# A change to a kernel

A Trainium2 kernel in Tile. Each change is traced through the code before it is run; then its result is given, and at the end why.

## The inputs

From the reference program:

~~~python
kernel_name = 'mk_flamingo_gated_d2_seqx_r4_202b23'
~~~

The reference program's inputs, by name, type and shape:

~~~text
x: float32 [16, 256, 256]
ctx_1024: float32 [16, 77, 256]
fside_BxSxS2_0: float32 [16, 256, 77]
mask_BxSxS2_ik1: int32 [16, 256, 77]
g_xattn: float32 [2]
g_ffn: float32 [2]
L0_xattn_ln1_g: float32 [256]
L0_xattn_ln1_b: float32 [256]
L0_xattn_ln2_g: float32 [256]
L0_xattn_ln2_b: float32 [256]
L0_xattn_Wq: float32 [256, 1024]
L0_xattn_Wkv: float32 [256, 2048]
L0_xattn_Wo: float32 [1024, 256]
L0_ffn_router_w: float32 [8, 256]
L0_ffn_expert_weights: float32 [8, 256, 256]
L1_xattn_wq_k: float32 [256, 256]
L1_xattn_wq_b: float32 [256]
L1_xattn_wk_k: float32 [256, 256]
L1_xattn_wk_b: float32 [256]
L1_xattn_wv_k: float32 [256, 256]
L1_xattn_wv_b: float32 [256]
L1_xattn_wo_k: float32 [256, 256]
L1_xattn_wo_b: float32 [256]
L1_ffn_Wq: float32 [256, 512]
L1_ffn_Wk: float32 [256, 512]
L1_ffn_Wv: float32 [256, 512]
L1_ffn_Wqa: float32 [256, 64]
L1_ffn_Wqb: float32 [64, 512]
L1_ffn_Wka: float32 [256, 64]
L1_ffn_Wkb: float32 [64, 512]
L1_ffn_Wg1a: float32 [256, 16]
L1_ffn_Wg1b: float32 [16, 512]
L1_ffn_bg1: float32 [512]
L1_ffn_Wg2a: float32 [256, 16]
L1_ffn_Wg2b: float32 [16, 512]
L1_ffn_bg2: float32 [512]
L1_ffn_We: float32 [256, 4]
L1_ffn_Wga: float32 [256, 64]
L1_ffn_Wgb: float32 [64, 512]
L1_ffn_norm_w: float32 [64]
L1_ffn_Wo: float32 [512, 256]
~~~

## The kernel

This version passes the check below. Parts that the changes do not touch are left out, as marked.

~~~python
from contextlib import ExitStack
import numpy as np
import concourse.bass as bass
import concourse.tile as tile
from concourse import mybir
from concourse._compat import with_exitstack
from concourse.masks import make_identity
F32 = mybir.dt.float32
I32 = mybir.dt.int32
AF = mybir.ActivationFunctionType
ALU = mybir.AluOpType
AX = mybir.AxisListType
PSUM = bass.MemoryType.PSUM
P = 128
B, S, D = 16, 256, 256
# ... lines 16 to 26 left out
    def __init__(self, tc, engine, tied=True):
        self.tc, self.engine, self.tied = tc, engine, tied
# ... lines 29 to 33 left out
def flamingo_kernel(tc: tile.TileContext, t, out):
    nc = tc.nc
    with tc.tile_pool(name="flag", bufs=1) as fp:
        check = {n: fp.tile(shape, F32, tag=n, name=n) for n, shape in (
            ("esum", [P, 2 * S]), ("rsum", [P, S]), ("most", [P, 2 * B]), ("uneven", [P, B]),
            ("gates", [P, 2 * B]), ("second", [P, 16]), ("logs", [P, 2 * B]),
# ... lines 40 to 48 left out
def layers(ctx: ExitStack, tc: tile.TileContext, t, out, check):
# ... lines 50 to 63 left out
    def load_w(name, rows, cols, pool=cp):
        w = pool.tile([P, rows // P, cols], F32, tag=name, name=name)
        src = t[name].rearrange("(k p) f -> p k f", p=P)
        step = min(rows // P, max(1, (1 << 20) // (P * cols * 4)))
        for k in range(0, rows // P, step):
            nc.sync.dma_start(out=w[:, k:k + step, :], in_=src[:, k:k + step, :])
# ... lines 70 to 112 left out
        before, offs = (ws1.tile(shape, F32, tag=n, name=n) for n, shape in (
            ("before", [P, 5, 32]), ("offs", [P, 2, 2, 8])))
# ... lines 115 to 123 left out
    ident = const("ident", [P, P])
    make_identity(nc, ident)
# ... lines 126 to 139 left out
    def layernorm(dst, src, p, n):
# ... lines 141 to 143 left out
        for i in range(n):
            dve3.bn_stats(bst[:p, i, :], src[:, i, :])
            dve3.bn_aggr(mv[:p, i, :], bst[:p, i, :])
        rsqrt_eps(rstd[:p, :n], mv[:p, :n, 1], 1.0, n, p)
        for i in range(n):
            dve3.tensor_scalar(dst[:, i, :], src[:, i, :], mv[:p, i, 0:1], rstd[:p, i:i + 1],
                                    ALU.subtract, ALU.mult)
    def moments(src, p=P, n=2, by_act=False):
# ... lines 152 to 154 left out
        for i in range(n):
            dve.bn_stats(bst[:p, i, :], src[:, i, :])
# ... lines 157 to 168 left out
    def normed(dst, src, mv, rs, p=P, n=2):
        for i in range(n):
            act.activation(dst[:, i, :], src[:, i, :], AF.Identity, bias=rs[:p, 1, i:i + 1],
# ... lines 172 to 177 left out
    def softmax_last(pool, tag, src, shape):
        a = shape[1]
        mx = st.tile([P, a], F32, tag=tag + "mx", name=tag + "mx")
        dve3.tensor_reduce(mx, src, AX.X, ALU.max)
        e = pool.tile(shape, F32, tag=tag, name=tag)
        dve3.tensor_tensor(e, src, bc(mx, shape, 2), ALU.subtract)
# ... lines 184 to 200 left out
    NK, KC = S + S2, 111
    def stage0():
        with ExitStack() as sx:
# ... lines 204 to 208 left out
            def bank(name):
                return pss.tile([P, 512], F32, tag="ps", name=name)
# ... lines 211 to 218 left out
            def keys_values(b):
                kvT[b] = w2.tile([P, 2, NK], F32, tag="kvT", name="kvT")
                for k in range(2):
                    ps = bank("tr")
                    for i in range(2):
                        nc.tensor.transpose(ps[:, i * P:(i + 1) * P], xn[b][:, i, k * P:(k + 1) * P], ident)
                    nc.tensor.transpose(ps[:, S:NK], cn[b][:, 0, k * P:(k + 1) * P], ident[:S2, :S2])
# ... lines 226 to 269 left out
            def values(b, m, i, p, den):
# ... lines 271 to 273 left out
                for j in range(2):
                    ps = bank("pT")
                    for c in range(3):
                        nc.tensor.transpose(ps[:KC, c * P:(c + 1) * P], p[:, j, c * KC:(c + 1) * KC], ident)
                    src = ps[:KC, :3 * P].rearrange("p (c q) -> p c q", c=3)
                    if j == 0:
                        nc.scalar.copy(pT[:, j], src)
                    else:
                        nc.vector.tensor_copy(pT[:, j], src)
# ... lines 283 to 291 left out
            def project(b):
                for i in range(2):
                    oT = w2.tile([P, 8, P], F32, tag="oT", name="oT")
                    for h in range(2):
                        ps = bank("oT")
                        for m in range(4):
                            nc.tensor.transpose(ps[:, m * P:(m + 1) * P],
                                                o[b][:, i, (4 * h + m) * P:(4 * h + m + 1) * P], ident)
# ... lines 300 to 325 left out
    class Route:
# ... lines 327 to 335 left out
        def norm(self, b):
            self.xn[b] = ws1.tile([P, 2, D], F32, tag=f"rxn{b % 2}", name="rxn")
            normed(self.xn[b], xs[b], *self.mv.pop(b))
        def turn(self, b, bank, portion=None):
# ... lines 340 to 347 left out
            for k in range(2):
                for i in range(2):
                    pe.transpose(ps[:, (2 * k + i) * P:(2 * k + i + 1) * P], xn[:, i, k * P:(k + 1) * P], ident)
            act.copy(xnT, ps.rearrange("p (k s) -> p k s", k=2))
        def logits(self, b, bank):
            ps, xnT = bank("rt"), self.xnT.pop(b)
# ... lines 354 to 362 left out
        def exps(self, b):
            z = self.ps.pop(b)[:, :, :8]
# ... lines 365 to 385 left out
        def weigh(self, b):
            (h1, h2), (m2, den) = self.hs[b], self.m2.pop(b)
# ... lines 388 to 404 left out
        def weighted(self, b):
            if b < 0:
                return []
            w, add, xn = self.e.pop(b), self.add.pop(b), self.xn.pop(b)
# ... lines 409 to 423 left out
        def place(self, b):
            (_, h1, h2), ps, count = self.hs.pop(b), self.ps.pop(b), check["rows"][:, b // 8]
            base = st.tile([P, 2, 2, 8], F32, tag="base", name="base")
            at = st.tile([P, 2, 2, 2, 8], F32, tag="at", name="at")
            row = st.tile([P, 2, 2, 2], F32, tag="row", name="row")
# ... lines 429 to 443 left out
        def next_gather(self):
            if not self.gathers:
                return
            b, i, k = self.gathers.pop(0)
# ... lines 448 to 463 left out
    def stage0_fast():
        with ExitStack() as sx:
# ... lines 466 to 469 left out
                return pairs.tile([P, 2, 512], F32, tag="ps", name=name)
            def bank(name):
                return pair(name)[:, 0, :]
# ... lines 473 to 486 left out
            def normed_y(b):
                y[b] = w1.tile([P, 2, D], F32, tag="y", name="y")
                normed(y[b], xs[b], *mvs.pop((b, "x")))
            def normed_all(b):
                xn[b] = w1.tile([P, 2, D], F32, tag="xn", name="xn")
                normed(xn[b], y.pop(b), *mvs.pop((b, "y")))
                if b in c_new:
                    n = c_count(c_new[b])
                    cn[b] = w1.tile([P, 1, D], F32, tag="cn", name="cn")
                    normed(cn[b][:n], cs[b][:n].unsqueeze(1), *mvs.pop((b, "c")), n, 1)
            def turn(b):
# ... lines 498 to 501 left out
                for k in range(2):
                    ps = both[:, k, :]
                    for i in range(2):
                        pe.transpose(ps[:, i * P:(i + 1) * P], xn[b][:, i, k * P:(k + 1) * P], ident)
                    if n:
                        pe.transpose(ps[:, S:S + n], cn[b][:n, 0, k * P:(k + 1) * P], ident[:n, :n])
# ... lines 508 to 528 left out
            def all_values(b, turns=lambda *a: None, between=()):
# ... lines 530 to 546 left out
                for c in range(2):
# ... lines 548 to 552 left out
                    if between:
                        between.pop(0)()
# ... lines 555 to 569 left out
            def scores(b, g):
                x_qk = qk.pop((b, g))
# ... lines 572 to 639 left out
            def warm(src, n):
                ps = bank("warm")
                for _ in range(n):
                    pe.matmul(ps[:, :D], ones, src, start=True, stop=True)
# ... lines 644 to 714 left out
            return pss.tile([P, 512], F32, tag="ps", name=name)
# ... lines 716 to 722 left out
    def w3_load(name, shape, src=None):
        x = c3(name, shape)
        src = t[src or name]
        weights.append((x, src if len(src.shape) == len(shape) else src.rearrange("(k p) f -> p k f", p=P)))
# ... lines 727 to 735 left out
    def load_weights(n):
        for x, src in weights[:n]:
            nc.sync.dma_start(out=x, in_=src)
# ... lines 739 to 741 left out
    def normed_T(pool, bank, xn):
        xnT = pool.tile([P, 2, S], F32, tag="xnT", name="xnT")
        ps = bank("tr")
        for k in range(2):
            for i in range(2):
                nc.tensor.transpose(ps[:, (2 * k + i) * P:(2 * k + i + 1) * P], xn[:, i, k * P:(k + 1) * P], ident)
        nc.scalar.copy(xnT, ps.rearrange("p (k s) -> p k s", k=2))
        return xnT
    def stage1():
        with ExitStack() as sx:
# ... lines 752 to 754 left out
            def bank(name):
                return pss.tile([P, 512], F32, tag="ps", name=name)
            def route(b):
# ... lines 758 to 760 left out
                ps = bank("rt")
# ... lines 762 to 805 left out
    def stage2():
        with ExitStack() as sx:
# ... lines 808 to 811 left out
            def bank(name):
                return pss.tile([P, 512], F32, tag="ps", name=name)
            def prepare(b):
# ... lines 815 to 825 left out
                for k in range(2):
                    nc.tensor.transpose(ps[:, k * S2:(k + 1) * S2], cs[b][:, k * P:(k + 1) * P], ident[:S2, :S2])
# ... lines 828 to 873 left out
            def values(b, i, pg, den, v):
                pT = w2.tile([S2, 16, P], F32, tag="pT", name="pT")
                for g in range(4):
                    ps = bank("pT")
                    for j in range(4):
                        nc.tensor.transpose(ps[:S2, j * P:(j + 1) * P], pg[:, 4 * g + j, :], ident)
                    src = ps[:S2, :].rearrange("p (j q) -> p j q", j=4)
                    if g == 3:
                        nc.vector.tensor_copy(pT[:, 4 * g:4 * g + 4, :], src)
                    else:
                        nc.scalar.copy(pT[:, 4 * g:4 * g + 4, :], src)
# ... lines 885 to 893 left out
                for k in range(2):
                    nc.tensor.transpose(ps[:, k * P:(k + 1) * P], o[:, k * P:(k + 1) * P], ident)
# ... lines 896 to 915 left out
    def stage1_fast(keep, prep, bank):
        with ExitStack() as sx:
# ... lines 918 to 923 left out
                return psx.tile([P, 512], F32, tag="ps", name=name)
# ... lines 925 to 935 left out
            def mask(b):
                mk = mks.pop(b)
# ... lines 938 to 974 left out
            def turned(u):
                x, _, e, lo, hi = place_of(u)
                ps = own_bank("xT")
                for i in range(lo, hi):
                    for k in range(2):
                        pe.transpose(ps[:, (2 * (i - lo) + k) * P:(2 * (i - lo) + k + 1) * P],
                                     xin[x][:, i, k * P:(k + 1) * P], ident)
# ... lines 982 to 984 left out
            def expert(u):
                x, half, e, lo, hi = place_of(u)
                ps, xt = own_bank("ex"), xT.pop(u)
# ... lines 988 to 997 left out
            last = B - 1
            half = 8 * per
            def weighted():
                for x in route.weighted(last):
                    x()
            weighted = []
            def weigh_rows(n):
                if n == 0:
                    weighted.extend(route.weighted(last))
                weighted[n]()
            steps = {0: [(route.ranks, last - 1, bank)], 1: [(route.place, last - 1), (route.stats, last)],
                     3: [(route.norm, last)], 5: [(route.turn, last, bank)], 6: [(route.logits, last, bank)],
                     7: [(route.exps, last)], 8: [(route.choose, last)], 9: [(route.weigh, last)],
                     10: [(route.ranks, last, bank), (weigh_rows, 0)], 11: [(weigh_rows, 1), (route.place, last)],
# ... lines 1012 to 1015 left out
            for n in range(4):
                steps.setdefault(2 + n, []).append((route.scatter, last - 1, n))
                steps.setdefault(13 + n, []).append((route.scatter, last, n))
# ... lines 1019 to 1044 left out
    class Prepare:
# ... lines 1046 to 1054 left out
        def norm(self, b):
            self.xn[b] = self.pool.tile([P, 2, D], F32, tag="xn", name="xn")
            normed(self.xn[b], xs[b], *self.mv.pop(b))
# ... lines 1058 to 1062 left out
        def turn(self, b):
            x, ps = self.xn.pop(b), self.bank("tr")
            xnT = self.xnT[b] = self.pool.tile([P, 2, S], F32, tag="xnT", name="xnT")
            for k in range(2):
                for i in range(2):
                    pe.transpose(ps[:, (2 * k + i) * P:(2 * k + i + 1) * P], x[:, i, k * P:(k + 1) * P], ident)
            act.copy(xnT, ps.rearrange("p (k s) -> p k s", k=2))
        def queries(self, b):
            xnT, ps = self.xnT.pop(b), self.bank("q")
# ... lines 1072 to 1078 left out
    def stage2_fast(prep, bank, begin):
        with ExitStack() as sx:
# ... lines 1081 to 1091 left out
            def scores(b, c):
# ... lines 1093 to 1101 left out
                if c == 0:
                    gpx[b] = bank("gpx")
                    act.copy(gpx[b][:S2, :S], gps.pop(b))
# ... lines 1105 to 1109 left out
            def values(b, c):
# ... lines 1111 to 1114 left out
                for lo, x in ((0, pgs.pop((b, c))), (S, es.pop((b, c)))):
# ... lines 1116 to 1124 left out
            def outputs(b, c):
                ps, rd = ods.pop((b, c))
# ... lines 1127 to 1130 left out
            def project(b):
                ps, x = bank("proj"), oT.pop(b)
# ... lines 1133 to 1176 left out
    def stage3():
        with ExitStack() as sx:
# ... lines 1179 to 1181 left out
            def bank(name):
                return pss.tile([P, 512], F32, tag="ps", name=name)
            def tokens(i):
                return slice(i * P, (i + 1) * P)
            def prepare(b):
# ... lines 1187 to 1189 left out
                low = w2.tile([P, 2, S], F32, tag="low", name="low")
                for c in range(2):
                    ps = bank("low")
# ... lines 1193 to 1195 left out
                    if c == 0:
                        nc.vector.tensor_copy(low[:, c, :], ps[:, :S])
                    else:
                        nc.vector.tensor_scalar(low[:, c, :], ps[:, :S], vec[:, V_ONE:V_ONE + 1], None, ALU.add)
                ps = bank("rt")
                for i in range(2):
                    for k in range(2):
                        nc.tensor.matmul(ps[:, 4 * i:4 * i + 4], xnT[:, k, tokens(i)], we3[:, k, :],
# ... lines 1204 to 1210 left out
                for i in range(2):
                    nc.tensor.transpose(ps[:4, i * P:(i + 1) * P], hot[:, i, :], ident)
                    nc.tensor.transpose(ps[:4, (2 + i) * P:(3 + i) * P], rw[:, i, :], ident)
# ... lines 1214 to 1216 left out
                for i in range(2):
                    nc.tensor.matmul(same[:, tokens(i)], hT[:, 0, tokens(i)], hT[:, 0, tokens(i)],
# ... lines 1219 to 1232 left out
                for i in range(2):
                    ps = bank("v")
                    for k in range(2):
                        nc.tensor.matmul(ps, xnT[:, k, tokens(i)], wv3[:, k, :], start=k == 0, stop=k == 1)
                    nc.scalar.copy(v[:, i, :], ps)
                    ps = bank("k2")
                    nc.tensor.matmul(ps, low[64:P, 0, tokens(i)], lbk[64:P, :], start=True, stop=True)
# ... lines 1240 to 1251 left out
                    for n, (lo, hi) in enumerate(((64, 81), (96, 113), (0, 64))):
                        ps = bank("z")
                        nc.tensor.matmul(ps, low[lo:hi, 1, tokens(i)], lbg[lo:hi, :], start=True, stop=True)
# ... lines 1255 to 1264 left out
                return b, xnT, low, em, am, v, k2, gk, gw, o
            def factors(m, n, xnT, low, em, k2, gk):
# ... lines 1267 to 1273 left out
                else:
                    for i in range(2):
                        nc.tensor.transpose(kq[:, tokens(i)], k2[:, i, cols], ident)
                    nc.tensor.matmul(kq[:, S:], lbk[:64, cols], low[:64, 0, :], start=True, stop=True)
# ... lines 1278 to 1321 left out
            def finish(b, gw, o):
# ... lines 1323 to 1332 left out
                for i in range(2):
                    ps = bank("oT")
                    for m in range(4):
                        nc.tensor.transpose(ps[:, m * P:(m + 1) * P], o[:, i, m * P:(m + 1) * P], ident)
# ... lines 1337 to 1346 left out
            for u in range(B):
                b, xnT, low, em, am, v, k2, gk, gw, o = ahead
                ready, done = None, []
                for m in range(4):
                    for n in range(2):
                        f = factors(m, n, xnT, low, em, k2, gk)
                        if ready is not None:
                            done.append(products(*ready, am))
                        ready = f
                        if len(done) == 2:
                            values(m - 1, *done, v, o)
                            done = []
                    if m == 0 and ended is not None:
                        finish(*ended)
                    if m == 1 and b + 1 < B:
                        ahead = prepare(b + 1)
                done.append(products(*ready, am))
                values(3, *done, v, o)
                ended = b, gw, o
            finish(*ended)
    def stage3_fast(early_bank):
        with ExitStack() as sx:
            w0 = w1 = sx.enter_context(tc.tile_pool(name="f3w0", bufs=1, side="right", reuse_waits="tile"))
            pss = None
            def of(b):
                return w1 if b % 2 else w0
            def bank(name):
                return pss.tile([P, 512], F32, tag="ps", name=name) if pss else early_bank(name)
            def tokens(i):
                return slice(i * P, (i + 1) * P)
            def matmul(*a, **k):
                tc.keep_in_program_order(nc.tensor.matmul(*a, **k))
            def transpose(*a):
                tc.keep_in_program_order(nc.tensor.transpose(*a))
            halves = w1.tile([P, P], F32, tag="halves", name="halves")
            nc.sync.dma_start(out=halves, in_=t["halves"])
            lbg2 = w1.tile([P, 512], F32, tag="lbg2", name="lbg2")
            nc.sync.dma_start(out=lbg2[:64], in_=t["lbg"][64:P, :])
            nc.sync.dma_start(out=lbg2[64:], in_=t["lbg"][:64, :])
            low2 = w1.tile([64, P], F32, tag="low2", name="low2")
            wo = w1.tile([P, 4, D], F32, tag="wo", name="wo")
            hots = [w1.tile([P, 2, 4], F32, tag=f"hot{n}", name=f"hot{n}") for n in range(2)]
            xn, xnT, low, lg, hT, em, am, lowd = {}, {}, {}, {}, {}, {}, {}, {}
            v, gw, u_, oT = {}, {}, {}, {}
            mvs = {}
            def bias(b):
                pool.tensor_tensor(xs[b], xs[b], bc(gbo, [P, 2, D], 1), ALU.add)
            def stats(b):
                mvs[b] = moments(xs[b])
            def norm(b):
                x = xn[b] = w0.tile([P, 2, D], F32, tag="xn", name="xn")
                mv, rs = mvs.pop(b)
                for i in range(2):
                    dve.tensor_scalar(x[:, i, :], xs[b][:, i, :], mv[:, i, 0:1], rs[:, 0, i:i + 1],
                                      ALU.subtract, ALU.mult)
            def norm_ahead(b):
                xn[b] = w0.tile([P, 2, D], F32, tag="xn", name="xn")
                normed(xn[b], xs[b], *mvs.pop(b))
            def turn(b):
                xnT[b] = of(b).tile([P, 2, S], F32, tag="xnT", name="xnT")
                ps = bank("tr")
                for k in range(2):
                    for i in range(2):
                        transpose(ps[:, (2 * k + i) * P:(2 * k + i + 1) * P], xn[b][:, i, k * P:(k + 1) * P], ident)
                act3.copy(xnT[b], ps.rearrange("p (k s) -> p k s", k=2))
            def turn_ahead(b):
                xnT[b] = of(b).tile([P, 2, S], F32, tag="xnT", name="xnT")
                turned_squares(xnT[b], xn[b], range(16))
            def lows(b):
                low[b] = of(b).tile([P, 2, S], F32, tag="low", name="low")
                ps = bank("low")
                for c in range(2):
                    for k in range(2):
                        matmul(ps[:, c * S:(c + 1) * S], la[:, k, c * P:(c + 1) * P], xnT[b][:, k, :],
                                         start=k == 0, stop=k == 1)
                dve3.tensor_copy(low[b][:, 0, :], ps[:, :S])
                dve3.tensor_scalar(low[b][:, 1, :], ps[:, S:], vec[:, V_ONE:V_ONE + 1], None, ALU.add)
                lowd[b] = of(b).tile([P, S], F32, tag="lowd", name="lowd")
                nc.sync.dma_start(out=lowd[b][64:], in_=low[b][:64, 1, :])
                if b > 0:
                    for r in range(0, 64, 32):
# ... lines 1428 to 1443 stand in the diff
                dve.reciprocal(den, den)
            def route(b):
                e, shape = e_.pop(b), [P, 2, 4]
                dve.tensor_tensor(e, e, bc(den_.pop(b), shape, 2), ALU.mult)
                m, q, c = (st.tile(x, F32, tag=n, name=n) for n, x in (("em", [P, 2]), ("eq", shape), ("ec", [P, 2])))
                dve.tensor_reduce(m, e, AX.X, ALU.max)
                first = bc(prio[:, 4:], shape, 1)
                dve.tensor_tensor(q, e, bc(m, shape, 2), ALU.is_equal)
                dve.tensor_tensor(q, q, first, ALU.mult)
                dve.tensor_reduce(c, q, AX.X, ALU.max)
                dve.tensor_tensor(q, q, bc(c, shape, 2), ALU.is_equal)
                dve.tensor_tensor(hots[b % 2], q, e, ALU.mult)
            def gates(b, i):
                if i == 0:
                    lg[b] = of(b).tile([P, 2, 2, 512], F32, tag="lg", name="lg")
                for n, (lo, hi) in enumerate(((64, 81), (96, 113))):
                    ps = bank("z")
                    matmul(ps, low[b][lo:hi, 1, tokens(i)], lbg[lo:hi, :], start=True, stop=True)
                    act3.activation(lg[b][:, i, n, :], ps, AF.Exp, scale=-1.0)
            def all_gates(b):
                lg[b] = of(b).tile([P, 2, 2, 512], F32, tag="lg", name="lg")
                two = psa.tile([P, 2, 512], F32, tag="sc", name="sc")
                one = [bank("z"), bank("z")]
                for i in range(2):
                    for n, (lo, hi) in enumerate(((0, 17), (32, 49))):
                        x, w = (low2[lo:hi, :], lbg2[lo:hi, :]) if i else (low[b][64 + lo:64 + hi, 1, tokens(0)],
                                                                         lbg[64 + lo:64 + hi, :])
                        matmul(two[:, n, :] if i else one[n], x, w, start=True, stop=True)
                act3.activation(lg[b][:, 0, 0, :], one[0], AF.Exp, scale=-1.0)
                act3.activation(lg[b][:, 1], two, AF.Exp, scale=-1.0)
                z_[b, "z"] = one[1]
            def gates_end(b):
                act3.activation(lg[b][:, 0, 1, :], z_.pop((b, "z")), AF.Exp, scale=-1.0)
            def gate_logs(b, i):
                act3.activation(lg[b][:, i], lg[b][:, i], AF.Ln, bias=1.0)
            def steepest(b, i):
                dve3.tensor_reduce(check["gates"][:, 2 * b + i:2 * b + i + 1],
                                        lg[b][:, i].rearrange("p n f -> p (n f)"), AX.X, ALU.max)
            def turn_hot(b):
                ps = bank("hT")
                for i in range(2):
                    transpose(ps[:4, tokens(i)], hots[b % 2][:, i, :], ident)
                z_[b, "hot"] = ps
            def turned_hot(b):
                hT[b] = of(b).tile([4, S], F32, tag="hT", name="hT")
                dve3.tensor_copy(hT[b], z_.pop((b, "hot"))[:4, :S])
            def pairs(b):
                x, both = hT.pop(b), bank("both")
                matmul(both[:, 0:S], x[:, :P], x, start=True, stop=True)
                matmul(both[:, S:3 * P], x[:, P:], x[:, P:], start=True, stop=True)
                em[b] = of(b).tile([P, 2, P], F32, tag="em", name="em")
                dve3.scalar_tensor_tensor(em[b], both.rearrange("p (i s) -> p i s", i=2)[:, :, :P], 0.0, dmask,
                                          ALU.is_gt, ALU.mult)
                am[b] = of(b).tile([P, 384], F32, tag="am", name="am")
                dve3.tensor_tensor(am[b], both[:, :384], amask, ALU.mult)
            def vals(b):
                v[b] = of(b).tile([P, 2, 512], F32, tag="v", name="v")
                for i in range(2):
                    ps = bank("v")
                    for k in range(2):
                        matmul(ps, xnT[b][:, k, tokens(i)], wv3[:, k, :], start=k == 0, stop=k == 1)
                    act3.copy(v[b][:, i, :], ps)
            def outgates(b):
                gw[b] = w2.tile([P, 4, S], F32, tag="gw", name="gw")
                two = [bank("zg"), bank("zg")]
                for i in range(2):
                    for h, (w, x) in enumerate(((lbg[0:64], low[b][0:64, 1, :]), (lbg2[64:], lowd[b][64:]))):
                        m = 2 * i + h
                        matmul(two[h][:, i * S:(i + 1) * S], w[:, m * P:(m + 1) * P], x, start=True, stop=True)
                for h, ps in enumerate(two):
                    e, zs = (w2.tile([P, 512], F32, tag=n, name=n) for n in ("eg", "zs"))
                    act3.activation(e, ps, AF.Exp, scale=-1.0)
                    act3.copy(zs, ps)
                    z_[b, h] = zs, e
            def outgates_end(b, h):
                zs, e = z_.pop((b, h))
                act3.activation(e, e, AF.Ln, bias=1.0)
                act3.activation(e, e, AF.Exp, scale=-1.0)
                pool3.tensor_tensor(gw[b][:, h::2, :], *(x.rearrange("p (m s) -> p m s", m=2) for x in (zs, e)), ALU.mult)
            def place(p):
                b, m = p // 4, p % 4
                return b, m, slice(m * P, (m + 1) * P)
            ee, kq, gq, gz, e2, fq, fk, rd, at, o = {}, {}, {}, {}, {}, {}, {}, {}, {}, {}
            def keys_queries(p):
                b, m, cols = place(p)
                kq[p] = psu.tile([P, 512], F32, tag="kq", name="kq")
                for w, lo in ((wk3, 0), (wq3, S)):
                    for k in range(2):
                        matmul(kq[p][:, lo:lo + S], w[:, k, cols], xnT[b][:, k, :],
                                         start=k == 0, stop=k == 1)
            def decays(p):
                b, m, cols = place(p)
                gq[p] = psu.tile([P, 512], F32, tag="gq", name="gq")
                gz[p] = psu.tile([P, 512], F32, tag="gz", name="gz")
                for n, (ps, mask) in enumerate(((gq[p], dmask), (gz[p], em[b]))):
                    for i in range(2):
                        matmul(ps[:, tokens(i)], lg[b][:, i, n, cols], mask[:, i, :], start=True, stop=True)
                    ee[p, n] = w2.tile([P, 2, S], F32, tag=f"ee{n}", name=f"ee{n}")
                    act3.activation(ee[p, n][:, 0, :], ps[:, :S], AF.Exp)
                    act3.activation(ee[p, n][:, 1, :], ps[:, :S], AF.Exp, scale=-1.0)
            def second(p):
                b, m, cols = place(p)
                matmul(gq[p][:, S:], lbk[:64, cols], low[b][:64, 0, :], start=True, stop=True)
                if b + (m > 0) < B:
                    keys_ahead(*((b + 1, m - 1) if m else (b, 3)), gz[p][:, S:])
                gz.pop(p)
            def keys_ahead(b, m, ps):
                if b not in e2:
                    e2[b] = w2.tile([P, 4, S], F32, tag="e2", name="e2")
                matmul(ps, lbk[64:P, m * P:(m + 1) * P], low[b][64:P, 0, :], start=True, stop=True)
                act3.activation(e2[b][:, m, :], ps, AF.Exp)
            def shares(b):
                ps = bank("den")
                x = e2[b].rearrange("p m (i q t) -> p (m i) q t", i=2, q=4)
                for q in range(4):
                    matmul(ps[32 * q:32 * q + 32, :S], halves[:, 48:80], x[:, :, q, :], start=True, stop=True)
                z_[b, "den"] = ps
            def shares_end(b):
                ps = z_.pop((b, "den"))
                den = w2.tile([P, 8, 32], F32, tag="dens", name="dens")
                dve3.transpose(den.rearrange("p x j -> p (x j)"), ps[:, :S])
                rd[b] = st.tile([P, 8, 2], F32, tag="kden", name="kden")
                flat = rd[b].rearrange("p x j -> p (x j)")
                most = check["second"].rearrange("p (x j) -> p x j", j=2)
                dve3.tensor_tensor(most, most, den[:, :, 0::16], ALU.max)
                dve3.reciprocal(rd[b], den[:, :, 0::16])
                pool3.tensor_tensor(check["rsum"][:, :16], check["rsum"][:, :16], flat, ALU.add)
            def factors(p):
                fk[p, 0] = w2.tile([P, 2, S], F32, tag="f0", name="f0")
                dve3.tensor_tensor(fk[p, 0], kq.pop(p).rearrange("p (w s) -> p w s", w=2), ee.pop((p, 0)),
                                        ALU.mult)
                fq[p, 0] = fk[p, 0][:, 1, :]
                fk[p, 0] = fk[p, 0][:, 0, :]
            def factors_second(p):
                e = ee.pop((p, 1))
                fk[p, 1] = w2.tile([P, S], F32, tag="k1", name="k1")
                b, m, _ = place(p)
                pool3.tensor_tensor(fk[p, 1], e2[b][:, m, :], e[:, 0, :], ALU.mult)
                fq[p, 1] = w2.tile([P, S], F32, tag="q1", name="q1")
                dve3.tensor_tensor(fq[p, 1], gq.pop(p)[:, S:], e[:, 1, :], ALU.mult)
            def products(p, n):
# ... lines 1585 to 1590 stand in the diff
                        matmul(ps[:, j, lo + i * P:hi + i * P], k[r, tokens(i)], q[r, lo:hi],
                                         start=True, stop=True)
                z_[p, n, "sc"] = ps
            def masked(p, n):
                b, m, cols = place(p)
                ps = z_.pop((p, n, "sc"))
                a = w2.tile([P, 2, 384], F32, tag=f"at{n}", name=f"at{n}")
                if n == 0:
                    at[p] = a
                    dve3.tensor_tensor(a, ps[:, :, :384], bc(amask, [P, 2, 384], 1), ALU.mult)
                else:
                    r = rd[b][:, 2 * m:2 * m + 2, :]
                    for lo, hi, i in ((0, S, 0), (S, 3 * P, 1)):
                        for j in range(2):
                            dve3.scalar_tensor_tensor(a[:, j, lo:hi], ps[:, j, lo:hi], r[:, i, j:j + 1],
                                                           am[b][:, lo:hi], ALU.mult, ALU.mult)
                    if p == last - 1:
                        at[p] = a
                        return
                    pool3.tensor_tensor(at[p], at[p], a, ALU.add)
            def values(p, first=True, end=True):
                b, m, cols = place(p)
                if m % 2 == 0:
                    o[b, m // 2] = psu.tile([P, 512], F32, tag="o", name="o")
                ps, a = o[b, m // 2], at[p] if not end else at.pop(p)
                base = m % 2 * S
                for i, (lo, hi, to) in enumerate(((0, S, base), (S, 3 * P, base + P))):
                    for j in range(2):
                        h = slice((2 * m + j) * 64, (2 * m + j + 1) * 64)
                        matmul(ps[64 * j:64 * j + 64, to:base + S], v[b][:, i, h], a[:, j, lo:hi],
                                         start=first and i == 0, stop=end and i == 1)
            sq = {}
            def squares(b, mp):
                if mp == 0:
                    u_[b] = w2.tile([P, 4, S], F32, tag="u", name="u")
                    oT[b] = w2.tile([P, 4, S], F32, tag="oT", name="oT")
                ps = o.pop((b, mp))
                sq[b, mp] = w2.tile([P, 512], F32, tag="sq", name="sq")
                act3.activation(sq[b, mp], ps, AF.Square)
                z_[b, mp, "o"] = ps
            def gated(b, mp):
                ps = z_.pop((b, mp, "o"))
                dve3.tensor_tensor(u_[b][:, 2 * mp:2 * mp + 2, :].rearrange("p m s -> p (m s)"), ps,
                                        gw[b][:, 2 * mp:2 * mp + 2, :].rearrange("p m s -> p (m s)"), ALU.mult)
            def scaled(b, mp, by=pool3, beside=()):
                ps = bank("ms")
                matmul(ps, halves, sq.pop((b, mp)), start=True, stop=True)
                for x in beside:
                    x()
                r = w2.tile([P, 512], F32, tag="r", name="r")
                act3.activation(r, ps, AF.Ln, bias=eps, scale=1.0 / 64,
                                     accum_out=check["logs"][:, 2 * b + mp:2 * b + mp + 1])
                act3.activation(r, r, AF.Exp, scale=-0.5)
                by.tensor_tensor(oT[b][:, 2 * mp:2 * mp + 2, :].rearrange("p m s -> p (m s)"),
                                        u_[b][:, 2 * mp:2 * mp + 2, :].rearrange("p m s -> p (m s)"), r, ALU.mult)
            def project(b):
                ps = bank("proj")
                for i in range(2):
                    for m in range(4):
                        matmul(ps[:, i * D:(i + 1) * D], oT[b][:, m, tokens(i)], wo[:, m, :],
                                         start=m == 0, stop=m == 3)
                dve3.scalar_tensor_tensor(xs[b], ps.rearrange("p (i d) -> p i d", i=2), gate[:, 3:4], xs[b],
                                               ALU.mult, ALU.add)
                nc.sync.dma_start(out=out[b].rearrange("(c p) d -> p c d", p=P), in_=xs[b])
            pp = {}
            def project_part(b, i, h):
                if h == 0:
                    pp[i] = psu.tile([P, 512], F32, tag=("kq", "gq")[i], name=("kq", "gq")[i])
                for m in (2 * h, 2 * h + 1):
                    matmul(pp[i][:, :D], oT[b][:, m, tokens(i)], wo[:, m, :], start=m == 0, stop=m == 3)
                if h == 1:
                    dve3.scalar_tensor_tensor(xs[b][:, i, :], pp[i][:, :D], gate[:, 3:4], xs[b][:, i, :],
                                              ALU.mult, ALU.add)
                    nc.sync.dma_start(out=out[b, tokens(i)], in_=xs[b][:, i, :])
            def warm():
                ps = bank("warm")
                for _ in range(2):
                    matmul(ps, ones, v[B - 1][:, 0, :], start=True, stop=True)
            start = {2: [(turn_hot, 1)]}
            copies = {2: [(turned_hot, 1)]}
            middle = {0: [(lows, 1)], 1: [(all_gates, 1)], 2: [(pairs, 1)], 3: [(scaled, 0, 0)]}
            rest = {0: [(bias, 2)], 1: [(route, 1)], 2: [(steepest, 1, 0), (stats, 2)], 3: [(steepest, 1, 1), (turn_ahead, 2)]}
            late = {1: [(scaled, -1, 1)], 2: [(project, -1)], 3: [(vals, 1)]}
            behind_mask = {0: [(route_logits, 1)]}
            by_rows = {0: [(outgates, 0)], 1: [(gates_end, 1)]}
            logs = {0: [(route_sums, 1), (outgates_end, 0, 0)], 1: [(outgates_end, 0, 1), (gate_logs, 1, 0)], 2: [(gate_logs, 1, 1), (norm_ahead, 2)]}
            def run(steps, p):
                for f, d, *a in steps.get(p % 4, ()):
                    if 0 <= p // 4 + d < B:
                        f(p // 4 + d, *a)
            for x in free:
# ... lines 1682 to 1688 stand in the diff
                yield
            psu = sx.enter_context(tc.tile_pool(name="f3psu", bufs=1, space=PSUM, side="right", reuse_waits="tile"))
            keys_queries(0)
            for f, *a in ((turn_hot, 0), (turned_hot, 0), (stats, 1), (pairs, 0), (norm, 1), (steepest, 0, 0),
                          (steepest, 0, 1)):
                f(*a)
            yield
            w1 = sx.enter_context(tc.tile_pool(name="f3w1", bufs=1, reuse_waits="tile"))
            w2 = sx.enter_context(tc.tile_pool(name="f3w2", bufs=2, reuse_waits="tile"))
            psa = sx.enter_context(tc.tile_pool(name="f3psa", bufs=1, space=PSUM, reuse_waits="tile"))
            pss = sx.enter_context(tc.tile_pool(name="f3ps", bufs=2, space=PSUM, reuse_waits="tile"))
            last = 4 * B
            decays(0)
            for m in range(0, 3, 2):
                ps = bank("k2")
                for n in range(m, min(m + 2, 3)):
                    keys_ahead(0, n, ps[:, n % 2 * S:n % 2 * S + S])
            second(0)
            factors(0)
            factors_second(0)
            dve3.tensor_scalar(wo, wo3, vec[:, V_NW:V_NW + 1], None, ALU.mult)
            def summed(p):
                values(p - 1)
                if p % 2 == 0:
                    squares((p - 1) // 4, (p - 1) % 4 // 2)
            for p in range(last):
                if p == 0:
                    turn(1)
                run(start, p)
                if p % 4 == 0:
                    shares(p // 4)
                if 0 < p:
                    masked(p - 1, 1)
                run(copies, p)
                if p % 4 == 0:
                    shares_end(p // 4)
                if 1 < p and p % 2 == 1:
                    gated((p - 2) // 4, (p - 2) % 4 // 2)
                if p + 1 < last:
                    keys_queries(p + 1)
                run(middle, p)
                run(rest, p)
                if p + 1 < last:
                    decays(p + 1)
                run(late, p)
                products(p, 0)
                masked(p, 0)
                run(behind_mask, p)
# ... lines 1737 to 1743 stand in the diff
                    second(p + 1)
                    factors_second(p + 1)
                run(logs, p)
                products(p, 1)
                if 0 < p and not inside:
                    summed(p)
            b, p = B - 1, last - 1
            values(p, end=False)
            masked(p, 1)
            project_part(b, 0, 0)
            values(p, first=False)
            ends = Verdict()
            ends.part("esum", "most", "uneven", "second", "rows")
            squares(b, 1)
            gated(b, 1)
            ends.part("rsum", "gates", "rsum2", "rsum0")
            scaled(b, 1, dve3, [lambda: project_part(b, 1, 0), warm])
            for i in range(2):
                project_part(b, i, 1)
            ends.part("logs")
            ends.end(bank("verdict"))
    class Verdict:
        bounds = {"esum": E_MOST, "rsum": R_MOST, "most": E_MOST, "uneven": 0.5, "second": E_MOST, "logs": E_MOST,
                  "gates": G_MOST, "rows": ROWS + 0.5, "rsum2": R_MOST, "rsum0": R_MOST}
        def __init__(self):
            self.r, self.n = st.tile([P, 10], F32, tag="vr", name="vr"), 0
        def part(self, *names):
            for name in names:
                r = self.r[:, self.n:self.n + 1]
                dve.tensor_reduce(r, check[name], AX.XY if name == "rows" else AX.X, ALU.max)
                dve.tensor_scalar(r, r, self.bounds[name], None, ALU.is_lt)
                self.n += 1
        def end(self, ps):
            r = self.r
            assert self.n == len(self.bounds)
            dve.tensor_reduce(r[:, 0:1], r, AX.X, ALU.min)
            dve.tensor_scalar(r[:, 0:1], r[:, 0:1], 0.0, None, ALU.is_equal)
            pe.matmul(ps[0:1, 0:1], r[:, 0:1], ones[:, 0:1], start=True, stop=True)
            dve.tensor_copy(check["bad"], ps[0:1, 0:1])
    if fast:
        with tc.tile_pool(name="ctx_side", bufs=1) as keep, tc.tile_pool(name="f12w2", bufs=2) as keep2:
            prep = Prepare(keep, keep2, shared_bank)
            stage1_fast(keep, prep, shared_bank)
            s1.close()
            last_stage = stage3_fast(shared_bank)
            next(last_stage)
            stage2_fast(prep, shared_bank, last_stage)
            next(last_stage)
        s_banks.close()
        for _ in last_stage:
            pass
    else:
        stage1()
        s1.close()
        stage2()
        s12.close()
        stage3()
def _arrays(i):
    f = {k: np.asarray(v) for k, v in i.items()}
    z = np.zeros
    def cols(v):
        return v.reshape(-1, P).T
    one = z((P, 1), np.float32)
    one[[80, 112]] = 1.0
    vec = np.concatenate(
        [cols(f["L0_xattn_ln1_g"]), cols(f["L0_xattn_ln1_b"]), cols(f["L0_xattn_ln2_g"]), cols(f["L0_xattn_ln2_b"]),
         cols(f["L1_xattn_wq_b"]), cols(f["L1_xattn_wk_b"]),
         np.concatenate([f["L1_ffn_norm_w"]] * 2)[:, None], one,
         np.broadcast_to(np.stack([f["g_xattn"][0], f["g_ffn"][0], f["g_xattn"][1], f["g_ffn"][1]]), (P, 4))], axis=1)
    la = np.concatenate([f["L1_ffn_Wqa"], f["L1_ffn_Wka"], f["L1_ffn_Wga"], f["L1_ffn_Wg1a"], z((D, 1), np.float32),
                         f["L1_ffn_We"], z((D, 11), np.float32), f["L1_ffn_Wg2a"], z((D, 16), np.float32)], axis=1)
    lbk = np.concatenate([f["L1_ffn_Wqb"], f["L1_ffn_Wkb"]], axis=0)
    lbg = np.concatenate([f["L1_ffn_Wgb"], f["L1_ffn_Wg1b"], f["L1_ffn_bg1"][None], z((15, 512), np.float32),
                          f["L1_ffn_Wg2b"], f["L1_ffn_bg2"][None], z((15, 512), np.float32)], axis=0)
    r = np.arange(P)
    s, u, h = r[:, None], r[None, :], r[None, :64]
    chunk = (s // 64 == u // 64) & (s <= u)
    rest = (s > h) & (s < 64)
    dmask = np.stack([np.concatenate([chunk, rest, s > u], axis=1),
                      np.concatenate([chunk, rest, s <= u], axis=1)], axis=1)
# ... lines 1824 to 1860 left out
~~~

## The check

Each version is built for the chip and then run in the instruction-level simulator with its race detector on. The run must end, and the outputs must be finite and agree with the reference within bounds. A version can fail by a data race, a semaphore race, a deadlock, NaN or inf, wrong values, a read of memory that it has not written, or a refusal by the build. The simulator fills memory that was never written with NaN and refuses most reads of bytes that still belong to an earlier tile. Tile gives a tile its slot at its first write; tiles of one tag take their slots in the order in which the code first writes them, while other ready work may be reordered; a deadlock over slots is found when the kernel is built.

## Change 1, to the kernel above

~~~diff
--- before.py
+++ after.py
@@ -1428,16 +1428,21 @@
                         dve3.tensor_scalar(low2[r:r + 32, :], ps[64 + r:96 + r, S + P:],
                                            vec[64 + r:96 + r, V_ONE:V_ONE + 1], None, ALU.add)
             e_, den_, z_ = {}, {}, {}
+            def route_rows(b, ps):
+                for i in range(2):
+                    transpose(ps[:, 64 * i:64 * i + 64], low[b][64:P, 1, tokens(i)], ident[64:P, 64:P])
+                z_["rt"] = ps
             def route_logits(b):
-                ps = bank("rt")
-                for i in range(2):
-                    transpose(ps[:, 64 * i:64 * i + 64], low[b][64:P, 1, tokens(i)], ident[64:P, 64:P])
-                src = ps[:, :P].rearrange("p (i e) -> p i e", i=2)[:, :, 17:21]
+                ps = z_.pop("rt")
+                src = ps.rearrange("p (i e) -> p i e", i=2)[:, :, 17:21]
                 mx = st.tile([P, 2], F32, tag="emx", name="emx")
                 dve.tensor_reduce(mx, src, AX.X, ALU.max)
                 e = e_[b] = st.tile([P, 2, 4], F32, tag="e", name="e")
                 dve.tensor_tensor(e, src, bc(mx, [P, 2, 4], 2), ALU.subtract)
                 act.activation(e, e, AF.Exp)
+            def route_first(b):
+                route_rows(b, bank("rt")[:, :P])
+                route_logits(b)
             def route_sums(b):
                 den = den_[b] = st.tile([P, 2], F32, tag="eden", name="eden")
                 dve.tensor_reduce(den, e_[b], AX.X, ALU.add)
@@ -1585,6 +1590,8 @@
                 b, m, cols = place(p)
                 q, k = fq.pop((p, n)), fk.pop((p, n))
                 ps = psa.tile([P, 2, 512], F32, tag="sc", name="sc")
+                if n == 0 and m == 0 and b + 1 < B:
+                    route_rows(b + 1, ps[:, 1, 384:])
                 for lo, hi, i in ((0, S, 0), (P, S, 1)):
                     for j in range(2):
                         r = slice(64 * j, 64 * j + 64)
@@ -1682,7 +1689,7 @@
                 x.tied = True
             yield
             for group in (((bias, 0), (stats, 0)), ((norm, 0),), ((turn, 0),), ((lows, 0),), ((gates, 0, 0),),
-                          ((gate_logs, 0, 0), (route_logits, 0)), ((route_sums, 0), (gates, 0, 1)),
+                          ((gate_logs, 0, 0), (route_first, 0)), ((route_sums, 0), (gates, 0, 1)),
                           ((route, 0), (vals, 0), (gate_logs, 0, 1), (bias, 1))):
                 for f, *a in group:
                     f(*a)
@@ -1737,7 +1744,7 @@
                 if p + 1 < last:
                     factors(p + 1)
                 run(by_rows, p)
-                inside = p % 4 in (1, 2) and p + 1 < last
+                inside = p % 4 > 0 and p + 1 < last
                 if inside:
                     summed(p)
                 if p + 1 < last:
~~~

### Trace

**Step 1. The hunks.**
- Hunk 1: the two transposes leave `route_logits` for `route_rows(b, ps)`, which stores `ps` in `z_["rt"]`. `route_logits` pops it. `route_first` runs both on `bank("rt")[:, :P]`.
- Hunk 2: `products(p, 0)` with `m == 0` and `b + 1 < B` calls `route_rows(b + 1, ps[:, 1, 384:])`. This is tag `sc`, pool `f3psa`, `bufs=1`, second bank, columns 384 to 511.
- Hunk 3: the prologue calls `route_first` for b = 0.
- Hunk 4: `inside` is now also true for `p % 4 == 3`, so `summed(p)` moves ahead of `second(p + 1)`, `factors_second`, `logs` and `products(p, 1)`. It touches tags `o` and `at0`.

**Step 2. Shapes.** `ps[:, 1, 384:]` is [128, 128]. The transposes write local columns 0:64 and 64:128, which are bank columns 384:448 and 448:512. The input is `low[b][64:P, 1, tokens(i)]`, [64, 128], so each output is [128, 64] fp32 inside one bank. The rearrange with `i=2` gives e = 64, and `17:21` reads bank columns 401:405 and 465:469, all written by the transposes. In `route_first` the slice `[:, :P]` has moved to the caller, and the view equals the old `src`.

**Step 3. The key `z_["rt"]`.** The prologue pushes and pops it inside `route_first(0)`. In the loop, `products(p, 0)` pushes when `p % 4 == 0` and `b + 1 < 16`. `behind_mask = {0: [(route_logits, 1)]}` pops when `p % 4 == 0` and `p // 4 + 1 < B`. At p = 0 there is a push and pop for b = 1, at p = 28 for b = 8, at p = 56 for b = 15, and at p = 60 neither. The two conditions coincide, so no pop meets an empty key.

**Step 4. Is `low[b + 1]` written first?** `middle = {0: [(lows, 1)], ...}` runs at `run(middle, p)`, earlier in the same trip than `products(p, 0)`. Its `dve3.tensor_scalar(low[b][:, 1, :], ...)` writes all 128 partitions of the part the transposes read. Tile tracks that read-after-write on the tile.

**Step 5. Do the scores overwrite the routed columns?** The matmul writes `ps[:, j, lo + i * P:hi + i * P]`. For (0, 256, 0) that is columns 0:256. For (128, 256, 1) it is columns 256:384. Columns 384:512 of bank 1 are not written by the scores. The scores use `start=True, stop=True`. The Trainium skill, PSUM — Partial Sum Buffer, states that such a matmul clears the written-bits of its bank but not the data, and that unwritten bytes stay readable by VectorE. No matmul accumulates in this tile, since each of the four is its own group, so cleared bits cost nothing. `masked(p, 0)` reads `ps[:, :, :384]` only.

**Step 6. Slot life of `sc`.** The order on trip p = 4 is as follows. The tile is first written by the transposes, then come the four matmuls, the read in `masked(4, 0)`, and the two reads of `src` in `route_logits(2)`. The next `sc` tile is the one in `products(4, 1)`. Tile releases a tile after all its accessors, so that first write waits for the subtract into `e`. Can this close a cycle? `route_logits` needs slots `emx` and `e` from `st`, whose earlier holders were read by `route_logits(1)` and by `route(1)` at p = 1, both earlier in program order. It depends on nothing in `products(4, 1)`. The new first write needs the `sc` tile of `products(3, 1)` released. Its reader `masked(p - 1, 1)` is issued at the top of trip 4, before `products(4, 0)`. Every wait points backwards in program order.

**Step 7. Bank conflicts in bank 1.** There are two kinds of pair.
- TensorE against VectorE: `route_logits` reads bank 1, and the j = 1 scores write other columns of it. These are two engines on one tile, and Tile serialises same-bank pairs of that kind. The reads also come last in the code.
- TensorE against TensorE: the transposes take both operands from partitions 64:128. The matmuls into bank 1 have j = 1, so `r = slice(64, 128)`. The Trainium skill, TensorE: Matmul & The Clock Gate, states that the row position follows the operands' start partition, and that matmuls start and end in program order. Both writers of bank 1 thus sit at row 64 with 64 rows. The j = 0 matmuls use rows 0:64 and write bank 0 only. The PSUM page's collision between different row tiles in one bank therefore does not arise inside this tile.

**Step 8. Neighbours and the removed `bank("rt")`.** On TensorE the transposes now follow `run(late, p)`, which has no entry for key 0, so they follow the `decays(p + 1)` matmuls into `gq` and `gz`, which are other tiles in other banks. The first score matmul after them (j = 0) writes bank 0. One `ps` tile fewer passes through `f3ps` (`bufs=2`) on trips with `p % 4 == 0`. The sequence there becomes `den`, `low`, `zg`, `zg`. `den` is last read in `shares_end` and `low` inside `lows`, both before `outgates` in the code, so both `zg` tiles get slots. The dropped tile removes only its own slot waits, and no data dependency rode on them.

**Step 9. Hunk 4, values.** For p = 3, 7, up to 59, `summed(p)` is `values(p - 1)` with m = 2. Since p is odd, `squares` is not called. `values(2)` pops `at[2]`, completed by `pool3.tensor_tensor(at[p], at[p], a, ALU.add)` in `masked(2, 1)` at the top of trip 3. It reads `v[0]`. `vals(1)` in `late` at p = 3 comes earlier in the trip under either order and writes through `of(1)`, while `v[0]` came from `of(0)`. For p = 63, `p + 1 < last` is false, so the trailing `summed(63)` runs as before. For p = 0, `inside` stays false and `0 < p` blocks the trailing call. Each p from 1 to 63 is still summed exactly once.

**Step 10. Slot of `o` (`f3psu`, `bufs=1`).** `values(2)` allocates `o[0, 1]` and needs `o[0, 0]` released. Its readers are `squares(0, 0)` in `summed(2)` on trip 2 and `gated(0, 0)` from `gated((p - 2) // 4, (p - 2) % 4 // 2)` near the top of trip 3. Both precede the new position. At p = 59 the same holds for `o[14, 1]` after `gated(14, 0)`. The accumulation is `start=first and i == 0` per j, on partitions 0:64 and 64:128, which are separate quadrants. `values(3)` follows at the end of trip 4 and writes columns 256:512, after the groups of `values(2)` have closed.

**Step 11. `at0` (`bufs=2`).** On trip 3, `at[2]` and `at[3]` hold both slots. `at[2]` is freed by `values(2)`, now earlier, and the next allocation is `masked(4, 0)`. The pressure on this tag falls. The bodies of `st`, `dve` and `act` are left out.

**Step 12. Weighing.** No step reaches a fault. The riskiest new access is the pair of transposes into `ps[:, 1, 384:]`, which shares a bank with the j = 1 scores. It is closed by `r = slice(64 * j, 64 * j + 64)`, which gives the same row tile as `low[b][64:P, ...]`, and by `hi + i * P` topping out at 384. The next risk is the longer hold on the single `sc` slot, whose waits all point backwards. The version is expected to pass.

Verdict before the run: it passes the check (chance of passing: 88 in 100).

### Result

The version passed the check. It also gave the right result on a Trainium2 chip.

## Why change 1 passed

A near version failed with a data race:

~~~text
PsumBankConflict: PSUM bank conflict (core 0): PE WRITE(sc_11478) and the earlier PE WRITE(sc_11478) both use PSUM bank 0, partitions 0-31, and nothing orders them: the earlier instruction is PE instruction #5187 and engine PE is only synchronized with PE instructions through #5181. PSUM collision: two Tensor Engine matmuls from different row tiles (stationary operands at SBUF partitions 64 and 0, tiling mode 64x128) write the same PSUM bank quadrant (partitions 0-127 and 0-127) without ordering. The PE array runs different row tiles of one tiling mode concurrently; on trn2 this is NRT error 1004 (PSUM_COLLISION) at 4 or more fp32 columns per matmul and silently wrong sums at 1-2 columns.
[cut]
~~~

From that version to this one:

~~~diff
--- before.py
+++ after.py
@@ -1592,5 +1592,5 @@
                 ps = psa.tile([P, 2, 512], F32, tag="sc", name="sc")
                 if n == 0 and m == 0 and b + 1 < B:
-                    route_rows(b + 1, ps[:, 0, 384:])
+                    route_rows(b + 1, ps[:, 1, 384:])
                 for lo, hi, i in ((0, S, 0), (P, S, 1)):
                     for j in range(2):
~~~

The weakest place is the pair of transposes that `route_rows` now writes into the `sc` tile, beside the score matmuls. The deciding rule stands in the Trainium skill, PSUM — Partial Sum Buffer: different row tiles must not write one bank at the same time, and software has to keep them apart. The message states the same rule and agrees with that page.

The transposes read `low[b][64:P, 1, tokens(i)]` and `ident[64:P, 64:P]`, so they sit at row 64. The scores take `r = slice(64 * j, 64 * j + 64)` and write `ps[:, j, ...]`: row 0 writes bank 0, row 64 writes bank 1. `ps[:, 1, 384:]` puts the transposes in the bank whose other writers share their row tile. Their columns 384:512 lie beyond the scores, which end at 256 + 128 = 384.

The near version passes `ps[:, 0, 384:]`. Its message names two PE writes of `sc_11478` in bank 0, with stationary operands at partitions 64 and 0. By the printed code these are a transpose and a j = 0 score matmul that follows it, since no other write into the first bank of an `sc` tile starts at partition 64. The columns were disjoint there too, which did not help.

Before the change the transposes had a tile of their own, `bank("rt")`, with no row-0 writer in it. The run on the chip gave the right result.

The trace in hindsight. Step 7 decided it: both writers of bank 1 start at partition 64, and the j = 0 matmuls write bank 0, the pairing on which the near version failed. No step that the verdict rests on is found false. Step 6 rested on the left-out pool `st` for the slots `emx` and `e`, and steps 4 and 7 on Tile's tracking through the left-out wrappers `dve` and `dve3`. Step 8 gave `den`, `low`, `zg`, `zg` for every trip with `p % 4 == 0`, which is not exact at the ends: trip 0 begins with the `tr` tile of `turn(1)`, and trip 60 has no `low` and had no `rt` to drop. The pass settles the doubt of step 12 over the longer hold on the single `sc` slot and the earlier allocation of `o` in step 10, since the build found no cycle.

To carry over. When a TensorE write is moved into spare columns of a PSUM bank that other matmuls write, compare the start partitions of the operands of every writer of that bank. Disjoint columns and program order do not separate different row tiles of one tiling mode that write the same PSUM bank quadrant.
